# A change to a kernel

A Trainium2 kernel in Tile for eight cores. Each change is traced through the code before it is run; then its result is given, and at the end why.

## The reference

~~~python
import numpy as np
import jax
import jax.numpy as jnp
def _softmax(x, axis=-1):
    return jax.nn.softmax(x, axis=axis)
def _gelu(x):
    return jax.nn.gelu(x, approximate=True)
def _silu(x):
    return jax.nn.silu(x)
def _sigmoid(x):
    return jax.nn.sigmoid(x)
def _layernorm(x, axis=-1, eps=1e-5):
    m = jnp.mean(x, axis=axis, keepdims=True)
    v = jnp.var(x, axis=axis, keepdims=True)
    return (x - m) / jnp.sqrt(v + eps)
def _scatter_add(tgt, idx, src, axis=0):
    return tgt.at[idx].add(src)
def _segment_sum(src, seg, n):
    return jax.ops.segment_sum(src, seg, n)
kernel_name = 'mk_rec_standalone_d1_rec_eca47e'
def setup_float32(seed: int = 0):
    np.random.seed(seed)
    _w = jnp.asarray
    def _rec_inputs():
        import jax
        import jax.numpy as jnp
        _rk = jax.random.key(0)
        r_x = -0.000520686 + 1.00062 * jax.random.normal(jax.random.fold_in(_rk, 1), (4096, 32, 16), jnp.float32)
        return r_x
    r_x = _rec_inputs()
    def _L0_rec_setup():
        import jax, jax.numpy as jnp
        import numpy as np
        EPS = 1e-05
        ROWS, FIELDS, EMB = (4096, 32, 16)
        def _batchnorm(h, gamma, beta):
            mean = jnp.mean(h, axis=(0, 2), keepdims=True)
            var = jnp.var(h, axis=(0, 2), keepdims=True)
            return (h - mean) * jax.lax.rsqrt(var + EPS) * gamma[None, :, None] + beta[None, :, None]
        def _cin_layer(out, x, W, b, gamma, beta):
            r, _, e = x.shape
            h = jnp.einsum('rne,rfe->rnfe', out, x).reshape(r, -1, e)
            h = jnp.einsum('rce,oc->roe', h, W) + b[None, :, None]
            return _batchnorm(h, gamma, beta)
        key = jax.random.key(0)
        k = jax.random.split(key, 5)
        x = jax.random.normal(k[0], (ROWS, FIELDS, EMB), dtype=jnp.float32)
        W1 = jax.random.normal(k[1], (128, 1024), dtype=jnp.float32) * (1.0 / np.sqrt(1024))
        b1 = jax.random.normal(k[2], (128,), dtype=jnp.float32) * 0.01
        W2 = jax.random.normal(k[3], (128, 2048), dtype=jnp.float32) * (1.0 / np.sqrt(2048))
        b2 = jax.random.normal(k[4], (128,), dtype=jnp.float32) * 0.01
        g1 = jnp.ones((128,), jnp.float32)
        beta1 = jnp.zeros((128,), jnp.float32)
        g2 = jnp.ones((128,), jnp.float32)
        beta2 = jnp.zeros((128,), jnp.float32)
        return {'x': x, 'W1': W1, 'b1': b1, 'g1': g1, 'beta1': beta1, 'W2': W2, 'b2': b2, 'g2': g2, 'beta2': beta2}
    _L0_rec_all = _L0_rec_setup()
    _L0_rec_in = {k: v for k, v in _L0_rec_all.items() if k in ('W1', 'b1', 'g1', 'beta1', 'W2', 'b2', 'g2', 'beta2', )}
    del _L0_rec_all
    return {
        "r_x": r_x,
        "L0_rec_W1": _L0_rec_in["W1"],
        "L0_rec_b1": _L0_rec_in["b1"],
        "L0_rec_g1": _L0_rec_in["g1"],
        "L0_rec_beta1": _L0_rec_in["beta1"],
        "L0_rec_W2": _L0_rec_in["W2"],
        "L0_rec_b2": _L0_rec_in["b2"],
        "L0_rec_g2": _L0_rec_in["g2"],
        "L0_rec_beta2": _L0_rec_in["beta2"],
    }
def reference_float32(r_x, L0_rec_W1, L0_rec_b1, L0_rec_g1, L0_rec_beta1, L0_rec_W2, L0_rec_b2, L0_rec_g2, L0_rec_beta2):
    import jax
    import jax.numpy as jnp
    def _L0_rec_ref(x, W1, b1, g1, beta1, W2, b2, g2, beta2):
        import jax, jax.numpy as jnp
        import numpy as np
        EPS = 1e-05
        ROWS, FIELDS, EMB = (4096, 32, 16)
        def _batchnorm(h, gamma, beta):
            mean = jnp.mean(h, axis=(0, 2), keepdims=True)
            var = jnp.var(h, axis=(0, 2), keepdims=True)
            return (h - mean) * jax.lax.rsqrt(var + EPS) * gamma[None, :, None] + beta[None, :, None]
        def _cin_layer(out, x, W, b, gamma, beta):
            r, _, e = x.shape
            h = jnp.einsum('rne,rfe->rnfe', out, x).reshape(r, -1, e)
            h = jnp.einsum('rce,oc->roe', h, W) + b[None, :, None]
            return _batchnorm(h, gamma, beta)
        h1 = _cin_layer(x, x, W1, b1, g1, beta1)
        out, direct1 = (h1[:, :64], h1[:, 64:])
        direct2 = _cin_layer(out, x, W2, b2, g2, beta2)
        agg = jnp.concatenate([direct1, direct2], axis=1)
        return agg.sum(axis=-1)
    y = _L0_rec_ref(r_x, L0_rec_W1, L0_rec_b1, L0_rec_g1, L0_rec_beta1, L0_rec_W2, L0_rec_b2, L0_rec_g2, L0_rec_beta2)
    return y
def setup_inputs():
    return {k: jnp.asarray(v).astype(jnp.bfloat16) for k, v in setup_float32(0).items()}
def reference(**inputs):
    out = reference_float32(**{k: v.astype(jnp.float32) for k, v in inputs.items()})
    return jax.tree.map(lambda v: v.astype(jnp.bfloat16), out)
~~~

## The kernel

This version passes the check below.

~~~python
from concourse import mybir
import concourse.bass as bass
MARKS = (0, 1, 2, 3, 8, 12, 16)
GROUPS = [(0, 1, 3), (0, 4, 3), (1, 4, 3), (2, 4, 3), (4, 5, 1), (3, 4, 3)]
POOL_GROUP = 5
ALL = [list(range(8))]
EPS = 1e-5
NTOK = 65536.0
def input_shard_spec():
    return {"r_x": (("core_a", "core_b", "hbm"), None, None)}
def kernel(tc, ins, outs):
    nc = tc.nc
    bf, f32 = mybir.dt.bfloat16, mybir.dt.float32
    A = mybir.ActivationFunctionType
    O = mybir.AluOpType
    X = mybir.AxisListType.X
    E = mybir.EngineType
    x, out = ins["r_x"], outs[0]
    diffs = set([0])
    for i, j, n in GROUPS:
        for k in range(n):
            d = (MARKS[j + k] - MARKS[i]) % 32
            diffs.add(min(d, 32 - d))
    assert diffs == set(range(17))
    with (
        tc.sbuf_pool(name="cst", bufs=1) as cp,
        tc.sbuf_pool(name="wrk", bufs=1) as wp,
        tc.tile_pool(name="dr", bufs=1, space=bass.MemoryType.DRAM) as dp,
        tc.psum_pool(name="ps", bufs=1) as pp,
        tc.manual_schedule(engines={E.PE, E.DVE, E.Activation, E.Pool, E.SP}),
    ):
        early = tc.sbuf_pool(name="early", bufs=1)
        ep = early.__enter__()
        cnt = [0]
        def psum(shape, dtype, bank):
            cnt[0] += 1
            return pp.tile(shape, dtype, name=f"ps{cnt[0]}", offset=2048 * bank)
        def p1_tile():
            return ep.tile([128, 3, 512], bf, name="p1", tag="p1", bufs=7)
        def psq_tile():
            return ep.tile([128, 1, 512], bf, name="psq", tag="psq", bufs=2)
        spare = {"p1": [p1_tile()], "psq": [psq_tile()]}
        wz = ep.tile([128, 512], bf, name="wz")
        nc.vector.memset(wz[:], 0.0)
        def keep_warm(n, bank):
            pz = psum([128, 512], f32, bank)
            for _ in range(n):
                nc.tensor.matmul(pz[:], lhsT=wz[:, 0:128], rhs=wz[:], start=True, stop=True)
        xs = ep.tile([128, 4, 32, 16], bf, name="xs")
        xv = x.rearrange("(p a) f e -> p a (f e)", a=4)
        w1 = ep.tile([128, 1024], bf, name="w1")
        w2 = ep.tile([128, 2048], bf, name="w2")
        nc.sync.dma_start(out=xs[:, 0].rearrange("p f e -> p (f e)"), in_=xv[:, 0])
        nc.scalar.dma_start(out=w1[:], in_=ins["L0_rec_W1"][:, :])
        nc.scalar.dma_start(out=w2[:], in_=ins["L0_rec_W2"][:, :])
        nc.sync.dma_start(out=xs[:, 1:4].rearrange("p a f e -> p a (f e)"), in_=xv[:, 1:4])
        warm = cp.tile([128, 1], f32, name="warm")
        nc.vector.memset(warm[:], 1.0)
        nc.scalar.activation(out=warm[:], in_=warm[:], func=A.Sqrt)
        ident = cp.tile([128, 128], bf, name="ident")
        nc.gpsimd.memset(ident[:], 1.0)
        nc.gpsimd.affine_select(out=ident[:], in_=ident[:], compare_op=O.is_equal, fill=0.0, base=0,
                                pattern=[[-1, 128]], channel_multiplier=1)
        perm = ep.tile([128, 6, 4, 32], bf, name="perm")
        idq = ident[:].rearrange("p (q f) -> p q f", q=4)
        for n_, m in enumerate(MARKS[1:]):
            nc.vector.tensor_copy(out=perm[:, n_, :, 0 : 32 - m], in_=idq[:, :, m:32])
            nc.vector.tensor_copy(out=perm[:, n_, :, 32 - m : 32], in_=idq[:, :, 0:m])
        gb_raw = cp.tile([128, 4], bf, name="gb_raw")
        for k, nm in enumerate(("g1", "beta1", "g2", "beta2")):
            nc.sync.dma_start(out=gb_raw[:, k : k + 1], in_=ins["L0_rec_" + nm][:].unsqueeze(1))
        gd_raw = cp.tile([128, 2], bf, name="gd_raw")
        for h in range(2):
            for k, nm in enumerate(("g1", "beta1")):
                nc.sync.dma_start(out=gd_raw[64 * h : 64 * h + 64, k : k + 1], in_=ins["L0_rec_" + nm][64:128].unsqueeze(1))
        e16 = cp.tile([64, 128], f32, name="e16")
        nc.gpsimd.memset(e16[:], 0.0)
        for i in range(4):
            nc.gpsimd.affine_select(out=e16[:], in_=e16[:], compare_op=O.not_equal, fill=1.0, base=-16 * i,
                                    pattern=[[-1, 16], [0, 8]], channel_multiplier=1)
        mask4 = cp.tile([64, 4], f32, name="mask4")
        nc.gpsimd.memset(mask4[:], 1.0)
        nc.gpsimd.affine_select(out=mask4[:], in_=mask4[:], compare_op=O.is_ge, fill=0.0, base=0,
                                pattern=[[-16, 4]], channel_multiplier=1)
        nc.gpsimd.affine_select(out=mask4[:], in_=mask4[:], compare_op=O.is_ge, fill=0.0, base=15,
                                pattern=[[16, 4]], channel_multiplier=-1)
        m1 = cp.tile([8, 128], bf, name="m1")
        nc.gpsimd.memset(m1[:], 1.0)
        nc.gpsimd.affine_select(out=m1[:], in_=m1[:], compare_op=O.is_equal, fill=0.0, base=0,
                                pattern=[[0, 16], [1, 8]], channel_multiplier=-1)
        m2 = cp.tile([8, 4, 4, 4, 8], bf, name="m2")
        m2f = m2[:].rearrange("b j q g h -> b (j q g h)")
        nc.gpsimd.memset(m2[:], 0.0)
        for j in range(4):
            nc.gpsimd.memset(m2[:, j, :, j, :], -1.0 / NTOK)
        nc.gpsimd.affine_select(out=m2f, in_=m2f, compare_op=O.is_equal, fill=0.0, base=0,
                                pattern=[[0, 64], [1, 8]], channel_multiplier=-1)
        we = ep.tile([128, 48, 48], bf, name="we")
        w1v = w1[:].rearrange("o (u v) -> o u v", u=32)
        def wdiag(u0, v0):
            return bass.AP(we.tensor, 48 * u0 + v0, [list(we.ap[0]), [49, 32]])
        wslot, pairs = {}, [None] * 17
        n0 = 1
        for g, (i, j, n) in enumerate(GROUPS):
            for k in range(n):
                half = (MARKS[j + k] - MARKS[i]) % 32 == 16
                wslot[g, k] = 16 if half else n0
                pairs[wslot[g, k]] = (MARKS[i], MARKS[j + k])
                n0 += not half
        pairs[0] = (0, 0)
        rt = [ep.tile([128, 6, 512], bf, name=f"rt{a}") for a in range(4)]
        xt = cp.tile([128, 4, 512], bf, name="xt")
        w1t = ep.tile([128, 17, 128], bf, name="w1t")
        w2p = ep.tile([128, 4, 4, 128], bf, name="w2p")
        def xpose(dst, a):
            for k in range(4):
                for q in range(4):
                    nc.tensor.transpose(dst[32 * q : 32 * q + 32, 128 * k : 128 * k + 128], xs[:, a, :, 4 * k + q], ident[:])
        def rotmm(a, n, bank):
            t = psum([128, 512], f32, bank)
            nc.tensor.matmul(t[:], lhsT=perm[:, n].rearrange("p q f -> p (q f)"), rhs=xt[:, a], start=True, stop=True)
            return rt[a][:, n], t[:]
        psq0 = ep.tile([128, 1, 512], bf, name="psq0")
        keep_warm(5, 5)
        px = [psum([128, 1024], bf, b) for b in (7, 6)]
        xpose(px[0][:, 0:512], 0)
        nc.vector.tensor_copy(out=xt[:, 0], in_=px[0][:, 0:512])
        rots = [rotmm(0, n, n) for n in range(3)]
        xpose(px[1][:, 0:512], 1)
        rots.append(rotmm(0, 3, 3))
        nc.scalar.copy(out=rots[0][0], in_=rots[0][1])
        nc.scalar.copy(out=rots[1][0], in_=rots[1][1])
        rots.append(rotmm(0, 4, 0))
        nc.scalar.copy(out=rots[2][0], in_=rots[2][1])
        rots.append(rotmm(0, 5, 1))
        nc.vector.tensor_copy(out=we[:, 0:32, 0:32], in_=w1v)
        nc.vector.tensor_copy(out=we[:, 0:32, 32:48], in_=we[:, 0:32, 0:16])
        nc.vector.tensor_copy(out=we[:, 32:48], in_=we[:, 0:16])
        nc.vector.tensor_copy(out=xt[:, 1], in_=px[1][:, 0:512])
        xpose(px[1][:, 512:1024], 2)
        nc.vector.tensor_copy(out=xt[:, 2], in_=px[1][:, 512:1024])
        nc.scalar.copy(out=rots[3][0], in_=rots[3][1])
        nc.scalar.copy(out=rots[4][0], in_=rots[4][1])
        xd1 = [None] + [dp.tile([4, 64, 512], bf, name=f"xd1_{a}") for a in range(1, 4)]
        xd2 = [dp.tile([32, 4, 512], bf, name=f"xd2_{a}") for a in range(4)]
        def spread(a):
            for h in range(2):
                nc.sync.dma_start(out=xd1[a][:, 32 * h : 32 * h + 32], in_=xt[:, a])
        def rotate(a):
            nc.sync.dma_start(out=rt[a][:, 0:3], in_=bass.AP(xd1[a].tensor, 512, [[64 * 512, 4], [512, 32], [1, 1536]]))
            for m in (4, 5, 6):
                nc.sync.dma_start(out=rt[a][:, m - 1], in_=xd1[a][:, MARKS[m] : MARKS[m] + 32])
        def write2(a):
            if a < 3:
                nc.sync.dma_start(out=xd2[a][:].rearrange("f q t -> q f t"), in_=xt[:, a])
                return
            for g in range(2):
                nc.sync.dma_start(out=xd2[a][:].rearrange("f q t -> f (q t)").rearrange("f (g q t) -> g q f t", g=2, q=4)[g],
                                  in_=xt[:, a, 256 * g : 256 * g + 256])
        def rest_of_x():
            xpose(px[0][:, 512:1024], 3)
            nc.scalar.copy(out=xt[:, 3], in_=px[0][:, 512:1024])
            spread(3)
            rotate(2)
            rotate(3)
        spread(1)
        spread(2)
        rotate(1)
        write2(0)
        def xsrc(a, j):
            s = xd2[a][8 * j : 8 * j + 8]
            return s.rearrange("f q t -> f (q t)").unsqueeze(0).to_broadcast([16, 8, 2048])
        for b in range(4):
            pw = psum([128, 4, 128], f32, (4, 5, 6, 4)[b])
            for d in range(4 * b, 4 * b + 4):
                u, v = pairs[d]
                for n_, w_ in enumerate([(u, v), (v, u)] if d else [(0, 0)]):
                    for q in range(4):
                        nc.tensor.matmul(pw[32 * q : 32 * q + 32, d % 4], lhsT=wdiag(*w_), rhs=ident[:],
                                         start=n_ == 0, stop=n_ == (d > 0))
            nc.scalar.copy(out=w1t[:, 4 * b : 4 * b + 4], in_=pw[:])
            if b == 0:
                pw = psum([128, 128], bf, 2)
                for q in range(4):
                    nc.tensor.transpose(pw[32 * q : 32 * q + 32], wdiag(*pairs[16]), ident[:])
                nc.scalar.copy(out=w1t[:, 16], in_=pw[:])
                nc.scalar.activation(out=psq0[:, 0], in_=xt[:, 0], func=A.Square)
        stp = [[cp.tile([128, (11, 16)[l]], f32, name=f"stp{l}{k}") for k in range(2)] for l in range(2)]
        sdt = [cp.tile([128, 6], f32, name=f"sdt{k}") for k in range(2)]
        for l in range(2):
            nc.gpsimd.memset(stp[l][0][:], 0.0)
            nc.gpsimd.memset(stp[l][1][:], 0.0)
            nc.gpsimd.memset(stp[l][1][:, (10, 15)[l] : (11, 16)[l]], EPS / 8.0)
            nc.gpsimd.memset(sdt[l][:], 0.0)
        nc.gpsimd.memset(sdt[1][64:128, 4:5], EPS / 8.0)
        gd = cp.tile([128, 2], f32, name="gd")
        nc.gpsimd.tensor_copy(out=gd[:, 0:1], in_=gd_raw[:, 0:1])
        nc.gpsimd.tensor_scalar(out=gd[:, 1:2], in0=gd_raw[:, 1:2], scalar1=16.0, scalar2=None, op0=O.mult)
        dup = cp.tile([128, 64], bf, name="dup")
        nc.gpsimd.tensor_tensor(out=dup[:], in0=ident[:, 0:64], in1=ident[:, 64:128], op=O.add)
        gb = cp.tile([128, 4], f32, name="gb")
        nc.gpsimd.tensor_copy(out=gb[:], in_=gb_raw[:])
        bn = cp.tile([128, 2], f32, name="bn")
        for l in range(2):
            nc.gpsimd.tensor_scalar(out=bn[:, l : l + 1], in0=gb[:, 2 * l + 1 : 2 * l + 2], scalar1=NTOK, scalar2=None, op0=O.mult)
        b16 = cp.tile([128, 2], f32, name="b16")
        for l in range(2):
            nc.gpsimd.tensor_scalar(out=b16[:, l : l + 1], in0=gb[:, 2 * l + 1 : 2 * l + 2], scalar1=16.0, scalar2=None, op0=O.mult)
        bm = cp.tile([64, 4], f32, name="bm")
        nc.gpsimd.tensor_scalar(out=bm[:], in0=mask4[:], scalar1=bn[0:64, 0:1], scalar2=None, op0=O.mult)
        zs = {}
        def newz(l, a):
            zs[l, a] = wp.tile([128, 2048], bf, name="z", tag="z", bufs=7)
            return zs[l, a]
        def esum(z, dst, lo, n=2048):
            t = wp.tile([128, 1024], bf, name="tree", tag="tree", bufs=1)
            nc.vector.tensor_tensor(out=t[lo:, 0 : n // 2], in0=z[lo:, 0 : n // 2], in1=z[lo:, n // 2 : n], op=O.add)
            while n > 512:
                n //= 2
                nc.vector.tensor_tensor(out=t[lo:, 0 : n // 2], in0=t[lo:, 0 : n // 2], in1=t[lo:, n // 2 : n], op=O.add)
            nc.vector.tensor_tensor(out=dst, in0=t[lo:, 0:128], in1=t[lo:, 128:256], op=O.add)
        def src(a, m, n):
            return rt[a][:, m - 1 : m - 1 + n] if m else xt[:, a : a + 1]
        def sq(a):
            p = spare["psq"].pop() if spare["psq"] else psq_tile()
            nc.scalar.activation(out=p[:, 0], in_=src(a, 0, 1)[:, 0], func=A.Square)
            return p
        def prod(a, g):
            i, j, n = GROUPS[g]
            eng = nc.gpsimd if g == POOL_GROUP else nc.vector
            p = spare["p1"].pop() if spare["p1"] else p1_tile()
            in0 = src(a, i, 1)
            eng.tensor_tensor(out=p[:, 0:n], in0=in0.to_broadcast([128, n, 512]) if n > 1 else in0,
                              in1=src(a, j, n), op=O.mult)
            return p
        def l1mm(acc, p, d, k, first, last, half=None):
            for q in range(4):
                s = slice(32 * q, 32 * q + 32)
                if half is None:
                    nc.tensor.matmul(acc[q], lhsT=w1t[s, d, :], rhs=p[s, k, :], start=first, stop=last)
                    continue
                for g in range(2):
                    nc.tensor.matmul(acc[q][64 * g : 64 * g + 64, 256 * half : 256 * half + 256],
                                     lhsT=w1t[s, d, 64 * half : 64 * half + 64], rhs=p[s, k, 256 * g : 256 * g + 256],
                                     start=first, stop=last)
        def bank_sum(t, z, dst):
            nc.vector.tensor_scalar(out=z, in0=t, scalar1=1.0, scalar2=0.0, op0=O.mult, op1=O.add, accum_out=dst)
        def bank_id(t, z, dst):
            nc.scalar.activation(out=z, in_=t, func=A.Identity, accum_out=dst)
        def bank_sq(t, dst):
            n = t.shape[1]
            junk = cp.tile([128, 512], bf, name="junk", tag="junk", bufs=2)
            nc.scalar.activation(out=junk[:, 0:n], in_=t, func=A.Square, scale=1.0 / 256.0, accum_out=dst)
        hx, xx = {}, {}
        def load_x(a, j):
            xx[a, j] = wp.tile([128, 2048], bf, name="xx", tag="xx", bufs=8)
            nc.sync.dma_start(out=xx[a, j][:], in_=xsrc(a, j))
        def load_h(a, i):
            hx[a, i] = wp.tile([128, 2048], bf, name="hx", tag="hx", bufs=8)
            if a < 3:
                nc.sync.dma_start(out=hx[a, i][:],
                                  in_=zs[0, a][16 * i : 16 * i + 16, :].unsqueeze(1).to_broadcast([16, 8, 2048]))
                return
            for g in range(2):
                nc.sync.dma_start(out=hx[a, i][:, 1024 * g : 1024 * g + 1024],
                                  in_=zs[0, a][64 * g + 16 * i : 64 * g + 16 * i + 16, 0:1024].unsqueeze(1).to_broadcast([16, 8, 1024]))
        def load_xh(a, part=slice(0, 8)):
            for f, n in (((load_x, 0), (load_h, 0), (load_x, 1), (load_x, 2), (load_x, 3),
                          (load_h, 1), (load_h, 2), (load_h, 3))[part]):
                f(a, n)
        sqs = {0: psq0}
        for a in range(4):
            bank = 4 * (a % 2)
            if a < 2:
                acc = psum([128, 2048], f32, bank)
                accq = [acc[:, 512 * q : 512 * q + 512] for q in range(4)]
            else:
                accq = [psum([128, 512], f32, bank + q)[:] for q in range(4)]
            ps = {0: prod(a, 0)}
            if a == 0:
                nc.vector.tensor_copy(out=rots[5][0], in_=rots[5][1])
            ps[POOL_GROUP] = prod(a, POOL_GROUP)
            for g in range(1, 5):
                ps[g] = prod(a, g)
            nc.vector.tensor_copy(out=w2p[:, a].rearrange("o j (n f) -> o j n f", n=16),
                                  in_=w2[:, 512 * a : 512 * a + 512].rearrange("o (n j f) -> o j n f", n=16, j=4))
            half = 0 if a == 3 else None
            l1mm(accq, sqs[a], 0, 0, True, False, half)
            for g in range(6):
                for k in range(GROUPS[g][2]):
                    l1mm(accq, ps[g], wslot[g, k], k, False, g == 5 and k == 2, half)
                if (a, g) == (0, 0):
                    rest_of_x()
            if a < 3:
                sqs[a + 1] = sq(a + 1)
                z = newz(0, a)
            if a < 2:
                bank_id(acc[:], z[:], stp[0][0][:, a : a + 1])
                nc.scalar.activation(out=acc[:], in_=acc[:], func=A.Square, scale=1.0 / 256.0,
                                     accum_out=stp[0][1][:, a : a + 1])
            elif a == 2:
                acc2 = accq
        acc3, ps3 = accq, ps
        load_xh(0, slice(0, 6))
        early.__exit__(None, None, None)
        late = tc.tile_pool(name="late", bufs=1, reuse_waits="tile")
        lp = late.__enter__()
        rcv1 = lp.tile([128, 8, 256], bf, name="rcv1")
        rA = lp.tile([128, 8, 384], bf, name="rA")
        rB = lp.tile([128, 8, 128], bf, name="rB")
        ot = lp.tile([128, 8, 4, 192], bf, name="ot")
        P2 = {}
        def prod2(a, c):
            P2[a, c] = lp.tile([128, 2048], bf, name="p2", tag="p2", bufs=16)
            eng = nc.gpsimd if c % 4 == 3 and (a, c) not in ((0, 3), (3, 11), (3, 15)) or (a, c) == (0, 0) else nc.vector
            eng.tensor_tensor(out=P2[a, c][:], in0=hx[a, c // 4][:], in1=xx[a, c % 4][:], op=O.mult)
        z2, z3 = zs[0, 2], newz(0, 3)
        s2c = lambda k, q: stp[0][k][:, 2 + q : 3 + q]
        bank_id(acc2[0], z2[:, 0:512], s2c(0, 0))
        bank_sq(acc2[0], s2c(1, 0))
        bank_sq(acc2[1], s2c(1, 1))
        for q in (2, 3, 1):
            bank_sum(acc2[q], z2[:, 512 * q : 512 * q + 512], s2c(0, q))
        for q in (2, 3):
            bank_sq(acc2[q], s2c(1, q))
        prod2(0, 0)
        pw2 = psum([128, 4, 4, 128], bf, 0)
        for i in range(4):
            for j in range(4):
                nc.tensor.transpose(pw2[:, i, j], w2p[:, i, j], ident[:])
        psel = psum([128, 512], f32, 2)
        nc.tensor.matmul(psel[:], lhsT=m1[:], rhs=m2f, start=True, stop=True)
        sel = cp.tile([128, 4, 128], bf, name="sel")
        for q in range(4):
            bank_sum(acc3[q][:, 0:256], z3[:, 256 * q : 256 * q + 256], stp[0][0][:, 6 + q : 7 + q])
            r = (q + 2) % 4
            bank_sq(acc3[r][:, 0:256], stp[0][1][:, 6 + r : 7 + r])
        l1mm(acc3, sqs[3], 0, 0, True, False, 1)
        for g in range(6):
            for k in range(GROUPS[g][2]):
                l1mm(acc3, ps3[g], wslot[g, k], k, False, g == 5 and k == 2, 1)
        w2t = cp.tile([128, 4, 4, 128], bf, name="w2t")
        nc.scalar.copy(out=w2t[:].rearrange("p i j o -> p (i j o)"), in_=pw2[:].rearrange("p i j o -> p (i j o)"))
        nc.scalar.copy(out=sel[:].rearrange("p j f -> p (j f)"), in_=psel[:])
        def gather(dst, *parts):
            with tc.collective(replica_groups=ALL, shared_outs=[dst[:]], sems=1) as cc:
                (recv,) = cc.sems
                n = 0
                for o, i in parts:
                    n += cc.remote_dma_broadcast_einops(o, i, remote_sem=recv, repeat="R p f -> S p R f")
                cc.wait_inc(recv, n, acquire=[dst[:]])
        def stats_out(l):
            st = cp.tile([128, 2], f32, name=f"st{l}")
            sta = cp.tile([128, 2, 8, 2], f32, name=f"sta{l}")
            if l == 0:
                for k in range(2):
                    nc.vector.tensor_reduce(out=st[0:64, k : k + 1], in_=stp[l][k][0:64], op=O.add, axis=X)
                for k in range(2):
                    nc.vector.tensor_reduce(out=st[64:128, k : k + 1], in_=stp[l][k][64:128, 6:10], op=O.add, axis=X)
                gather(sta, (sta[0:64, 0], st[0:64]), (sta[0:64, 1], st[64:128]))
            else:
                for k in range(2):
                    nc.vector.tensor_reduce(out=st[:, k : k + 1], in_=stp[l][k][:], op=O.add, axis=X)
                gather(sta, (sta[:, 0], st[:]))
            return sta
        def stats_in(nm, sta, p, h):
            tot = cp.tile([128, 2], f32, name=f"tot{nm}")
            nc.vector.tensor_reduce(out=tot[p], in_=sta[p, 0:h].rearrange("p h r k -> p k (h r)"), op=O.add, axis=X)
            v = cp.tile([128, 2], f32, name=f"v{nm}")
            nc.vector.scalar_tensor_tensor(out=v[p, 0:1], in0=tot[p, 0:1], scalar=1.0 / NTOK / NTOK, in1=tot[p, 0:1],
                                           op0=O.mult, op1=O.mult)
            nc.vector.tensor_scalar(out=v[p, 0:1], in0=tot[p, 1:2], scalar1=v[p, 0:1], scalar2=EPS,
                                    op0=O.subtract, op1=O.max)
            nc.scalar.activation(out=v[p, 0:1], in_=v[p, 0:1], func=A.Sqrt)
            nc.vector.reciprocal(out=v[p, 1:2], in_=v[p, 0:1])
            return tot, v[p, 1:2]
        def affine(nm, tot, rstd, gam, bet16):
            ab = cp.tile([128, 3], f32, name=f"ab{nm}")
            nc.vector.tensor_scalar(out=ab[:, 2:3], in0=tot[:, 0:1], scalar1=-16.0 / NTOK, scalar2=None, op0=O.mult)
            nc.vector.tensor_scalar(out=ab[:, 0:1], in0=rstd, scalar1=gam, scalar2=None, op0=O.mult)
            nc.vector.scalar_tensor_tensor(out=ab[:, 1:2], in0=ab[:, 2:3], scalar=ab[:, 0:1], in1=bet16,
                                           op0=O.mult, op1=O.add)
            return ab
        sta = stats_out(0)
        prod2(0, 1)
        tot, rstd = stats_in("h", sta, slice(0, 64), 2)
        gate = dp.tile([64, 32], f32, name="gate")
        nc.sync.dma_start(out=gate[:], in_=sta[0:64].rearrange("p h r k -> p (h r k)"))
        load_xh(0, slice(6, 8))
        for a in range(1, 4):
            write2(a)
        load_xh(1)
        sn4 = cp.tile([64, 2, 4], f32, name="sn4")
        nc.vector.tensor_scalar(out=sn4[:, 0], in0=mask4[:], scalar1=rstd, scalar2=gb[0:64, 0:1], op0=O.mult, op1=O.mult)
        pe_ = psum([128, 8], f32, 3)
        nc.tensor.matmul(pe_[:, 0:4], lhsT=e16[:], rhs=sn4[:, 0], start=True, stop=True)
        nc.vector.scalar_tensor_tensor(out=sn4[:, 1], in0=sn4[:, 0], scalar=tot[0:64, 0:1], in1=bm[:], op0=O.mult, op1=O.subtract)
        pe2 = psum([128, 8], f32, 2)
        nc.tensor.matmul(pe2[:, 0:4], lhsT=e16[:], rhs=sn4[:, 1], start=True, stop=True)
        sc = cp.tile([128, 2, 4], f32, name="sc")
        w2s = cp.tile([128, 4, 4, 128], bf, name="w2s")
        w2n = cp.tile([128, 4, 4, 128], bf, name="w2n")
        for i in range(4):
            nc.vector.tensor_scalar(out=w2s[:, i], in0=w2t[:, i], scalar1=pe_[:, i : i + 1], scalar2=None, op0=O.mult)
        nc.scalar.copy(out=sc[:, 1], in_=pe2[:, 0:4])
        for i in range(4):
            nc.scalar.activation(out=w2n[:, i], in_=w2t[:, i], func=A.Copy, scale=sc[:, 1, i : i + 1])
        load_xh(2)
        load_xh(3)
        for q in range(4):
            bank_id(acc3[q][:, 256:512], z3[:, 1024 + 256 * q : 1280 + 256 * q], sdt[0][:, q : q + 1])
            bank_sq(acc3[q][:, 256:512], sdt[1][:, q : q + 1])
        for c in range(2, 16):
            prod2(0, c)
        vt = cp.tile([128, 128], bf, name="vt")
        ab_h = cp.tile([128, 1], f32, name="ab_h")
        d2a = cp.tile([128, 384], bf, name="d2a")
        d2b = cp.tile([128, 128], bf, name="d2b")
        def linear(accq, a, start, stop):
            for q in range(4):
                s = slice(32 * q, 32 * q + 32)
                nc.tensor.matmul(accq[q], lhsT=vt[s, :], rhs=xt[s, a, :], start=start, stop=stop)
        def chunk(accq, a, c, q, start, stop):
            nc.tensor.matmul(accq[q], lhsT=w2s[:, c // 4, c % 4, :],
                             rhs=P2[a, c][:, 512 * q : 512 * q + 512], start=start, stop=stop)
        def evac2(acc, a):
            z = newz(1, a)
            nc.scalar.activation(out=z[:], in_=acc[:], func=A.Identity, accum_out=stp[1][0][:, 3 + a : 4 + a])
            nc.scalar.activation(out=acc[:], in_=acc[:], func=A.Square, scale=1.0 / 256.0,
                                 accum_out=stp[1][1][:, 3 + a : 4 + a])
        acc = [psum([128, 512], f32, q) for q in range(4)]
        accq = [t[:] for t in acc]
        for c in range(3):
            for q in range(3):
                chunk(accq, 0, c, q, c == 0, False)
        for c in range(3):
            chunk(accq, 0, c, 3, c == 0, False)
        for c in range(3, 16):
            for q in range(4):
                chunk(accq, 0, c, q, False, False)
            if c == 9:
                pv = psum([128, 128], f32, 4)
                for k in range(16):
                    nc.tensor.matmul(pv[:], lhsT=sel[:, k % 4, :], rhs=w2n[:, k // 4, k % 4, :], start=k == 0, stop=k == 15)
                nc.scalar.copy(out=vt[:], in_=pv[:])
        linear(accq, 0, False, True)
        z = newz(1, 0)
        for q in range(4):
            bank_id(accq[q], z[:, 512 * q : 512 * q + 512], stp[1][0][:, q : q + 1])
            bank_sq(accq[q], stp[1][1][:, q : q + 1])
        std = cp.tile([128, 2], f32, name="std")
        for k in range(2):
            nc.vector.tensor_reduce(out=sdt[k][64:128, 5:6], in_=stp[0][k][64:128, 0:6], op=O.add, axis=X)
        for k in range(2):
            nc.vector.tensor_reduce(out=std[:, k : k + 1], in_=sdt[k][:], op=O.add, axis=X)
        for c in range(16):
            prod2(1, c)
        ov = out.rearrange("(r p a) c -> p r (a c)", r=8, p=128)
        for a in range(1, 4):
            if a < 3:
                acc = psum([128, 2048], f32, 4 * (a % 2))
                accq = [acc[:, 512 * q : 512 * q + 512] for q in range(4)]
            else:
                units = [(256 * u, 256) for u in range(7)] + [(1792, 128), (1920, 128)]
                acc3 = [psum([128, n], f32, (4 + b) % 8) for b, (lo, n) in enumerate(units)]
                accq = [t[:] for t in acc3]
            if a < 3:
                linear(accq, a, True, False)
            else:
                def unit_linear(us):
                    for u in us:
                        lo, n = units[u]
                        q, o = lo // 256 % 4, lo // 1024 * 256 + lo % 256
                        nc.tensor.matmul(accq[u], lhsT=vt[32 * q : 32 * q + 32, :], rhs=xt[32 * q : 32 * q + 32, 3, o : o + n],
                                         start=True, stop=False)
                def unit_chunk(u, c):
                    lo, n = units[u]
                    nc.tensor.matmul(accq[u], lhsT=w2s[:, c // 4, c % 4, :], rhs=P2[3, c][:, lo : lo + n],
                                     start=False, stop=c == 15)
                unit_linear(range(4))
            if a < 3:
                for c in range(16):
                    for q in range(4):
                        chunk(accq, a, c, q, False, c == 15)
                evac2(acc, a)
                for c in range(16):
                    if c == 6:
                        esum(zs[1, a - 1], d2a[:, 128 * (a - 1) : 128 * a], 0)
                    prod2(a + 1, c)
                if a == 1:
                    staD = cp.tile([128, 2, 8, 2], f32, name="staD")
                    gather(staD, *[(staD[o : o + 64, (64 - i) // 64], std[i : i + 64]) for o in (0, 64) for i in (0, 64)])
            else:
                esum(zs[1, 2], d2a[:, 256:384], 0)
                gather(rA, (rA[:], d2a[:]))
                totd, rstdd = stats_in("d", staD, slice(0, 128), 2)
                t1 = affine("d", totd, rstdd, gd[:, 0:1], gd[:, 1:2])
                d1 = cp.tile([128, 512], bf, name="d1")
                for b in range(3):
                    esum(zs[0, b], d1[64:128, 128 * b : 128 * b + 128], 64)
                esum(zs[0, 3][:, 1024:2048], d1[:, 384:512], 0, 1024)
                nc.vector.tensor_scalar(out=ab_h[:], in0=t1[:, 1:2], scalar1=0.5, scalar2=None, op0=O.mult)
                nc.vector.tensor_scalar(out=d1[64:128, 0:384], in0=d1[64:128, 0:384], scalar1=t1[64:128, 0:1],
                                        scalar2=t1[64:128, 1:2], op0=O.mult, op1=O.add)
                nc.vector.tensor_scalar(out=d1[:, 384:512], in0=d1[:, 384:512], scalar1=t1[:, 0:1], scalar2=ab_h[:],
                                        op0=O.mult, op1=O.add)
                snd1 = cp.tile([128, 256], bf, name="snd1")
                z = newz(1, 3)
                t = wp.tile([128, 1024], bf, name="tree", tag="tree", bufs=1)
                for u, (lo, n) in enumerate(units):
                    if u == 0:
                        for c in range(16):
                            for v in range(4):
                                unit_chunk(v, c)
                    if u == 4:
                        unit_linear(range(4, 9))
                    if u > 3:
                        for c in range(16):
                            unit_chunk(u, c)
                    if u == 6:
                        py = psum([128, 256], f32, 5)
                        for b in range(3):
                            nc.tensor.matmul(py[:, 64 * b : 64 * b + 64], lhsT=d1[64:128, 128 * b : 128 * b + 128],
                                             rhs=ident[64:128, 64:128], start=True, stop=True)
                        nc.tensor.matmul(py[:, 192:256], lhsT=d1[:, 384:512], rhs=dup[:], start=True, stop=True)
                        nc.scalar.copy(out=snd1[:], in_=py[:])
                        gather(rcv1, (rcv1[:], snd1[:]))
                        nc.gpsimd.tensor_copy(out=ot[:, :, :, 0:64], in_=rcv1[:].rearrange("p r (a c) -> p r a c", a=4))
                    bank_sum(acc3[u][:], z[:, lo : lo + n], stp[1][0][:, 6 + u : 7 + u])
                    bank_sq(acc3[u][:], stp[1][1][:, 6 + u : 7 + u])
                    if u == 8:
                        sta = stats_out(1)
                    w = n
                    d = z[:, lo : lo + n]
                    while w > 128:
                        w //= 2
                        e = t[:, 512 - w : 512]
                        nc.vector.tensor_tensor(out=e, in0=d[:, 0:w], in1=d[:, w : 2 * w], op=O.add)
                        d = e
                    if u == 0:
                        nc.vector.tensor_copy(out=t[:, 0:128], in_=d)
                    else:
                        nc.vector.tensor_tensor(out=d2b[:] if u == 8 else t[:, 0:128], in0=t[:, 0:128], in1=d, op=O.add)
        gather(rB, (rB[:], d2b[:]))
        tot, rstd = stats_in("2", sta, slice(0, 128), 1)
        s2 = affine("2", tot, rstd, gb[:, 2:3], b16[:, 1:2])
        bank = 0
        for r in range(8):
            for lo, hi in ((0, 2), (2, 4)) if r == 0 else ((0, 4),):
                ha = min(hi, 3)
                nc.vector.tensor_scalar(out=rA[:, r, 128 * lo : 128 * ha], in0=rA[:, r, 128 * lo : 128 * ha],
                                        scalar1=s2[:, 0:1], scalar2=s2[:, 1:2], op0=O.mult, op1=O.add)
                if hi == 4:
                    nc.vector.tensor_scalar(out=rB[:, r], in0=rB[:, r], scalar1=s2[:, 0:1], scalar2=s2[:, 1:2], op0=O.mult, op1=O.add)
                pt = psum([128, 4, 128], bf, (5 + bank % 4) % 8)
                bank += 1
                for a in range(lo, hi):
                    nc.tensor.transpose(pt[:, a], rA[:, r, 128 * a : 128 * a + 128] if a < 3 else rB[:, r], ident[:])
                nc.scalar.copy(out=ot[:, r, lo:hi, 64:192], in_=pt[:, lo:hi])
                nc.sync.dma_start(out=ov[:, r, 192 * lo : 192 * hi], in_=ot[:, r, lo:hi].rearrange("p a c -> p (a c)"))
        late.__exit__(None, None, None)
~~~

## The check

Each version is built for the chip and then run in the instruction-level simulator with its race detector on. The run must end, and the outputs must be finite and agree with the reference within bounds. A version can fail by a data race, a semaphore race, a deadlock, NaN or inf, wrong values, a read of memory that it has not written, or a refusal by the build. The simulator fills memory that was never written with NaN and refuses most reads of bytes that still belong to an earlier tile. Tile gives a tile its slot at its first write; tiles of one tag take their slots in the order in which the code first writes them, while other ready work may be reordered; a deadlock over slots is found when the kernel is built.

## Change 1, to the kernel above

~~~diff
--- before.py
+++ after.py
@@ -210,7 +210,7 @@
         nc.gpsimd.tensor_scalar(out=bm[:], in0=mask4[:], scalar1=bn[0:64, 0:1], scalar2=None, op0=O.mult)
         zs = {}
         def newz(l, a):
-            zs[l, a] = wp.tile([128, 2048], bf, name="z", tag="z", bufs=7)
+            zs[l, a] = wp.tile([128, 2048], bf, name="z", tag="z", bufs=6)
             return zs[l, a]
         def esum(z, dst, lo, n=2048):
             t = wp.tile([128, 1024], bf, name="tree", tag="tree", bufs=1)
@@ -291,8 +291,9 @@
                     l1mm(accq, ps[g], wslot[g, k], k, False, g == 5 and k == 2, half)
                 if (a, g) == (0, 0):
                     rest_of_x()
+            for b in {0: (1, 2), 1: (3,)}.get(a, ()):
+                sqs[b] = sq(b)
             if a < 3:
-                sqs[a + 1] = sq(a + 1)
                 z = newz(0, a)
             if a < 2:
                 bank_id(acc[:], z[:], stp[0][0][:, a : a + 1])
@@ -339,6 +340,11 @@
         for g in range(6):
             for k in range(GROUPS[g][2]):
                 l1mm(acc3, ps3[g], wslot[g, k], k, False, g == 5 and k == 2, 1)
+        raw = cp.tile([128, 4, 64], f32, name="raw")
+        pr = psum([128, 3, 64], f32, 1)
+        for b in range(3):
+            for e in range(16):
+                nc.tensor.matmul(pr[:, b], lhsT=zs[0, b][:, 128 * e : 128 * e + 128], rhs=ident[:, 64:128], start=e == 0, stop=e == 15)
         w2t = cp.tile([128, 4, 4, 128], bf, name="w2t")
         nc.scalar.copy(out=w2t[:].rearrange("p i j o -> p (i j o)"), in_=pw2[:].rearrange("p i j o -> p (i j o)"))
         nc.scalar.copy(out=sel[:].rearrange("p j f -> p (j f)"), in_=psel[:])
@@ -374,11 +380,11 @@
             nc.scalar.activation(out=v[p, 0:1], in_=v[p, 0:1], func=A.Sqrt)
             nc.vector.reciprocal(out=v[p, 1:2], in_=v[p, 0:1])
             return tot, v[p, 1:2]
-        def affine(nm, tot, rstd, gam, bet16):
+        def affine(nm, tot, rstd, gam, bet16, p=slice(0, 128)):
             ab = cp.tile([128, 3], f32, name=f"ab{nm}")
-            nc.vector.tensor_scalar(out=ab[:, 2:3], in0=tot[:, 0:1], scalar1=-16.0 / NTOK, scalar2=None, op0=O.mult)
-            nc.vector.tensor_scalar(out=ab[:, 0:1], in0=rstd, scalar1=gam, scalar2=None, op0=O.mult)
-            nc.vector.scalar_tensor_tensor(out=ab[:, 1:2], in0=ab[:, 2:3], scalar=ab[:, 0:1], in1=bet16,
+            nc.vector.tensor_scalar(out=ab[p, 2:3], in0=tot[p, 0:1], scalar1=-16.0 / NTOK, scalar2=None, op0=O.mult)
+            nc.vector.tensor_scalar(out=ab[p, 0:1], in0=rstd, scalar1=gam, scalar2=None, op0=O.mult)
+            nc.vector.scalar_tensor_tensor(out=ab[p, 1:2], in0=ab[p, 2:3], scalar=ab[p, 0:1], in1=bet16,
                                            op0=O.mult, op1=O.add)
             return ab
         sta = stats_out(0)
@@ -405,6 +411,7 @@
         nc.scalar.copy(out=sc[:, 1], in_=pe2[:, 0:4])
         for i in range(4):
             nc.scalar.activation(out=w2n[:, i], in_=w2t[:, i], func=A.Copy, scale=sc[:, 1, i : i + 1])
+        nc.scalar.copy(out=raw[:, 0:3], in_=pr[:])
         load_xh(2)
         load_xh(3)
         for q in range(4):
@@ -413,7 +420,12 @@
         for c in range(2, 16):
             prod2(0, c)
         vt = cp.tile([128, 128], bf, name="vt")
-        ab_h = cp.tile([128, 1], f32, name="ab_h")
+        vt3 = cp.tile([128, 128], bf, name="vt3")
+        nc.gpsimd.memset(vt3[:], 0.0)
+        ones = cp.tile([128, 128], f32, name="ones")
+        nc.gpsimd.memset(ones[:], 1.0)
+        dg = cp.tile([128, 2, 64], f32, name="dg")
+        nc.gpsimd.memset(dg[:], 0.0)
         d2a = cp.tile([128, 384], bf, name="d2a")
         d2b = cp.tile([128, 128], bf, name="d2b")
         def linear(accq, a, start, stop):
@@ -443,6 +455,11 @@
                 for k in range(16):
                     nc.tensor.matmul(pv[:], lhsT=sel[:, k % 4, :], rhs=w2n[:, k // 4, k % 4, :], start=k == 0, stop=k == 15)
                 nc.scalar.copy(out=vt[:], in_=pv[:])
+                nc.scalar.copy(out=vt3[96:128], in_=pv[96:128])
+                pr = psum([128, 64], f32, 5)
+                for e in range(8):
+                    nc.tensor.matmul(pr[:], lhsT=z3[:, 1024 + 128 * e : 1152 + 128 * e], rhs=dup[:], start=e == 0, stop=e == 7)
+                nc.scalar.copy(out=raw[:, 3], in_=pr[:])
         linear(accq, 0, False, True)
         z = newz(1, 0)
         for q in range(4):
@@ -482,29 +499,33 @@
                 for c in range(16):
                     for q in range(4):
                         chunk(accq, a, c, q, False, c == 15)
+                    if (a, c) == (2, 13):
+                        pb = psum([128, 2, 64], f32, 4)
+                        nc.tensor.matmul(pb[:].rearrange("p k c -> p (k c)"), lhsT=ones[:], rhs=dg[:].rearrange("p k c -> p (k c)"),
+                                         start=True, stop=True)
                 evac2(acc, a)
                 for c in range(16):
                     if c == 6:
                         esum(zs[1, a - 1], d2a[:, 128 * (a - 1) : 128 * a], 0)
+                    if (a, c) == (2, 2):
+                        totd, rstdd = stats_in("d", staD, slice(64, 128), 2)
+                        abd = affine("d", totd, rstdd, gd[64:128, 0:1], gd[64:128, 1:2], slice(64, 128))
+                        for k in range(2):
+                            nc.vector.tensor_scalar(out=dg[64:128, k], in0=ident[64:128, 64:128], scalar1=abd[64:128, k : k + 1],
+                                                    scalar2=None, op0=O.mult)
                     prod2(a + 1, c)
                 if a == 1:
                     staD = cp.tile([128, 2, 8, 2], f32, name="staD")
-                    gather(staD, *[(staD[o : o + 64, (64 - i) // 64], std[i : i + 64]) for o in (0, 64) for i in (0, 64)])
+                    gather(staD, (staD[64:128, 0], std[64:128]), (staD[64:128, 1], std[0:64]))
             else:
                 esum(zs[1, 2], d2a[:, 256:384], 0)
                 gather(rA, (rA[:], d2a[:]))
-                totd, rstdd = stats_in("d", staD, slice(0, 128), 2)
-                t1 = affine("d", totd, rstdd, gd[:, 0:1], gd[:, 1:2])
-                d1 = cp.tile([128, 512], bf, name="d1")
-                for b in range(3):
-                    esum(zs[0, b], d1[64:128, 128 * b : 128 * b + 128], 64)
-                esum(zs[0, 3][:, 1024:2048], d1[:, 384:512], 0, 1024)
-                nc.vector.tensor_scalar(out=ab_h[:], in0=t1[:, 1:2], scalar1=0.5, scalar2=None, op0=O.mult)
-                nc.vector.tensor_scalar(out=d1[64:128, 0:384], in0=d1[64:128, 0:384], scalar1=t1[64:128, 0:1],
-                                        scalar2=t1[64:128, 1:2], op0=O.mult, op1=O.add)
-                nc.vector.tensor_scalar(out=d1[:, 384:512], in0=d1[:, 384:512], scalar1=t1[:, 0:1], scalar2=ab_h[:],
-                                        op0=O.mult, op1=O.add)
                 snd1 = cp.tile([128, 256], bf, name="snd1")
+                s4 = snd1[:].rearrange("p (a c) -> p a c", a=4)
+                nc.vector.tensor_tensor(out=raw[:], in0=raw[:], in1=pb[:, 0:1].to_broadcast([128, 4, 64]), op=O.mult)
+                nc.vector.tensor_tensor(out=s4, in0=raw[:], in1=pb[:, 1:2].to_broadcast([128, 4, 64]), op=O.add)
+                gather(rcv1, (rcv1[:], snd1[:]))
+                nc.gpsimd.tensor_copy(out=ot[:, :, :, 0:64], in_=rcv1[:].rearrange("p r (a c) -> p r a c", a=4))
                 z = newz(1, 3)
                 t = wp.tile([128, 1024], bf, name="tree", tag="tree", bufs=1)
                 for u, (lo, n) in enumerate(units):
@@ -513,19 +534,12 @@
                             for v in range(4):
                                 unit_chunk(v, c)
                     if u == 4:
-                        unit_linear(range(4, 9))
+                        unit_linear(range(4, 8))
+                    if u == 8:
+                        nc.tensor.matmul(accq[8], lhsT=vt3[:], rhs=xt[:, 3, 384:512], start=True, stop=False)
                     if u > 3:
                         for c in range(16):
                             unit_chunk(u, c)
-                    if u == 6:
-                        py = psum([128, 256], f32, 5)
-                        for b in range(3):
-                            nc.tensor.matmul(py[:, 64 * b : 64 * b + 64], lhsT=d1[64:128, 128 * b : 128 * b + 128],
-                                             rhs=ident[64:128, 64:128], start=True, stop=True)
-                        nc.tensor.matmul(py[:, 192:256], lhsT=d1[:, 384:512], rhs=dup[:], start=True, stop=True)
-                        nc.scalar.copy(out=snd1[:], in_=py[:])
-                        gather(rcv1, (rcv1[:], snd1[:]))
-                        nc.gpsimd.tensor_copy(out=ot[:, :, :, 0:64], in_=rcv1[:].rearrange("p r (a c) -> p r a c", a=4))
                     bank_sum(acc3[u][:], z[:, lo : lo + n], stp[1][0][:, 6 + u : 7 + u])
                     bank_sq(acc3[u][:], stp[1][1][:, 6 + u : 7 + u])
                     if u == 8:
~~~

### Trace

1. The hunks, in order:
 - `newz`: tag "z" goes from 7 slots to 6.
 - L1 loop: `sq(1)` and `sq(2)` now follow a=0, and `sq(3)` follows a=1 (tag "psq", 2 slots).
 - After the second half of the L1 matmuls: `raw` f32 and `pr` [128,3,64] f32 at bank 1, with 48 matmuls.
 - `affine`: gains a partition slice `p`.
 - After `w2n`: scalar copy of `pr` into `raw[:, 0:3]`.
 - New `vt3`, `ones`, `dg` with gpsimd memsets; `ab_h` goes.
 - c == 9 of the a=0 chunks: `vt3[96:128]`, a second `pr` at bank 5, `raw[:, 3]`.
 - a=2: `pb` at bank 4 from `ones` and `dg` inside the chunk loop; stats, affine and `dg` writes inside the `prod2` loop; `staD` holds only partitions 64 to 127.
 - a=3: `d1` and its sums go; `snd1` comes from `raw` and `pb`; the `rcv1` gather moves earlier.
 - Unit 8 uses `vt3` at u == 8; `py` goes.

2. z slots. First writes run z(0,0), (0,1), (0,2), (0,3), (1,0), (1,1), (1,2), (1,3). With six slots, (1,2) takes the bytes of (0,0) and (1,3) those of (0,1). Does any reader of the old tiles come later? The `esum(zs[0, b], ...)` lines at a=3 are gone. The remaining readers are the `load_h` DMAs and the 48 `pr` matmuls, all written before the a=0 chunks, while (1,2) is first written in `evac2` of a=2. `esum(zs[1, a - 1])` reads only (1,0) to (1,2). The smaller pool holds.

3. psq slots. `sq(1)` pops the spare tile (slot 0), `sq(2)` makes a tile (slot 1), and `sq(3)` needs slot 0. The reader of `sq(1)` is `l1mm(accq, sqs[1], ...)` at a=1, written before `sq(3)`. `xt[:, 3]` is written in `rest_of_x` at (0,0), before `sq(3)`. ScalarE waits on PE there, and the a=1 matmuls need nothing that follows `sq(3)`. Closed.

4. First `pr`, bank 1. `pw2` is [128,4,4,128] bf16, 4096 bytes from bank 0, so it covers banks 0 and 1. Its only reader, `nc.scalar.copy(out=w2t...)`, is written after the `pr` matmuls. Is that a cycle? `pr` gets its bytes at its first write, so PE stalls until `pw2` is released. The ScalarE work ahead of the w2t copy is `bank_sq(acc3[r][:, 0:256])` and older, which needs PE work issued before `pr`. The copy itself needs the transposes, also before `pr`. So ScalarE reaches the copy without `pr`, and PE goes on. The `raw[:, 0:3]` copy precedes the a=0 chunks that take bank 1 again.

5. `pr` contents. For b, sixteen blocks: e=0 takes columns 0:128, e=7 takes 896:1024, e=15 takes 1920:2048. The output is [128 columns, 64 channels], the sum over e of rows 64 to 127, the transposed form of the old `esum`. All of `zs[0, 0..2]` is written earlier by `bank_id` and `bank_sum`. start is at e=0 and stop at e=15, one group after another in the bank; the three groups use disjoint columns and each closes before the next opens, so the clearing of bits that the Trainium skill's PSUM page describes harms no open sum.

6. Second `pr`, bank 5. Bank 5 held `acc3[1]`, whose last readers (`bank_id` and `bank_sq` on columns 256:512) are written earlier. `z3[:, 1024:2048]` is filled by those `bank_id` calls. e=0 reads 1024:1152 and e=7 reads 1920:2048. `dup` adds the two partition halves, so `raw[:, 3]` is also a sum over 16 embeddings. Right.

7. `vt3` and unit 8. (1920,128) gives q=3 and o=256+128=384, so the old operands were partitions 96 to 127 of `vt` and `xt[:, 3, 384:512]`. `vt3` is zero below 96 and holds `pv[96:128]` above; `xt` is finite, so the full-height product is the same. Bank 4 is free of unit 0 by then.

8. `staD`. The two parts fill `[64:128, 0]` from `std[64:128]` and `[64:128, 1]` from `std[0:64]`. `stats_in("d", staD, slice(64, 128), 2)` and `affine` touch only 64 to 127, so the unwritten half is never read. `gd` is built over all partitions. Closed.

9. `pb` and `dg`: who writes `dg` before the matmul reads it? The a=2 iteration runs in this order. First the chunk loop, c = 0 to 15, with at c=13 `nc.tensor.matmul(pb[:]..., lhsT=ones[:], rhs=dg[:]...)`. Then `evac2(acc, 2)`. Then a separate `for c in range(16)` loop, with at c=2 `stats_in`, `affine` and `nc.vector.tensor_scalar(out=dg[64:128, k], ...)`. The c=13 of the first loop therefore precedes the c=2 of the second. The a=1 iteration runs neither condition. The only earlier writer of `dg` is `nc.gpsimd.memset(dg[:], 0.0)`. Tile derives its dependences from the written order, so the later VectorE write is ordered behind the matmul's read rather than ahead of it. The matmul multiplies ones by zeros, and `pb` is 0 in all 128 columns.

10. The consequence. At a=3, `raw` becomes raw × 0 = 0 and `s4` becomes 0 + 0 = 0. `snd1` is all zeros on every core, the `rcv1` gather carries zeros, and `ot[:, :, :, 0:64]` is zero. The reference has direct1 there: normalised values summed over 16 embeddings, far from zero. No later line computes `pb` again. 64 of every 192 output columns are finite and wrong.

11. Could something stop the run earlier? `pb` sits in bank 4 and is read by VectorE at a=3, after `unit_linear(range(4))` writes unit 0 in the same bank. PE stalls there until the two `tensor_tensor` lines. VectorE's path to them is `prod2(3, c)`, whose slots are freed by a=2 chunks already issued, `stats_in("d", ...)`, `affine` and the `dg` writes, which need `staD` and the Sqrt that ScalarE issues after `evac2(2)`, `esum(zs[1, 1])`, which needs `evac2(1)`, and `esum(zs[1, 2])`, which needs `evac2(2)`. None needs unit 0, so no cycle. `pb` at c=13 needs `evac2(1)` finished, and that needs only a=1 chunks. The `raw` operations take one PSUM input each, which the Trainium skill's PSUM page allows for VectorE. The float32 matmul writes 128 columns, 512 bytes.

12. Weighing. The zero `pb` is certain on every schedule, since written order fixes which `dg` the matmul sees. It is initialised memory, so neither NaN nor an unwritten read arises, and the read and write are ordered, so no race. The bank stalls in steps 4 and 11 are the only lesser doubts, and they trace without a cycle. The forecast is a run that ends with finite, wrong direct1 columns.

Verdict before the run: it gives wrong values (chance of passing: 4 in 100).

### Result

The version gave wrong values.

~~~text
AssertionError: relative error 5.772075e-01 > 2e-2
assert 0.5772074682288566 < 0.02
~~~

## Trying a fix

Steps 9 and 10 found it: `pb` is computed from a zero `dg`. Zeros in 64 of 192 columns of similar size predict an error near the square root of 1/3, 0.577, as reported against 0.02. Filling `dg` just before that matmul keeps `pb` at c=13.

~~~diff
--- before.py
+++ after.py
@@ -501,4 +501,9 @@
                         chunk(accq, a, c, q, False, c == 15)
                     if (a, c) == (2, 13):
+                        totd, rstdd = stats_in("d", staD, slice(64, 128), 2)
+                        abd = affine("d", totd, rstdd, gd[64:128, 0:1], gd[64:128, 1:2], slice(64, 128))
+                        for k in range(2):
+                            nc.vector.tensor_scalar(out=dg[64:128, k], in0=ident[64:128, 64:128], scalar1=abd[64:128, k : k + 1],
+                                                    scalar2=None, op0=O.mult)
                         pb = psum([128, 2, 64], f32, 4)
                         nc.tensor.matmul(pb[:].rearrange("p k c -> p (k c)"), lhsT=ones[:], rhs=dg[:].rearrange("p k c -> p (k c)"),
@@ -508,10 +513,4 @@
                     if c == 6:
                         esum(zs[1, a - 1], d2a[:, 128 * (a - 1) : 128 * a], 0)
-                    if (a, c) == (2, 2):
-                        totd, rstdd = stats_in("d", staD, slice(64, 128), 2)
-                        abd = affine("d", totd, rstdd, gd[64:128, 0:1], gd[64:128, 1:2], slice(64, 128))
-                        for k in range(2):
-                            nc.vector.tensor_scalar(out=dg[64:128, k], in0=ident[64:128, 64:128], scalar1=abd[64:128, k : k + 1],
-                                                    scalar2=None, op0=O.mult)
                     prod2(a + 1, c)
                 if a == 1:
~~~

The matmul at c=13 now reads the filled diagonals, so `pb` carries scale and shift. The new risk is a wait: PE waits for VectorE and the Sqrt, which need `staD`. Its senders need only a=1 chunks and `prod2(2, c)`, and `prod2(3, c)` and `evac2(acc, 2)` come later in written order, so no cycle arises. No tile is added. An error matching a zeroed third leaves little room for a second fault. Chance of passing: 92 in 100.

The patched version passed the check.

The pass confirms that filling `dg` before the c=13 matmul mends the values and that no second fault fails the check; the patched version was not run on a chip. The patch cures the fault and keeps the change. VectorE now meets the wait for `staD` before `prod2(3, 0)`, not after `prod2(3, 1)`. The fill could also stand at the head of the a=2 iteration.

## Why change 1 failed

A tile read returns what the writes above it in the written order left there: Tile derives its dependences from that order, so a later fill is held behind the read. Before the change, `stats_in`, `affine` and the `d1` lines all stood above the `py` matmuls that read their result. A chip would be harmed too: the program itself multiplies by zeros in an order that its own dependences enforce.

The trace in hindsight. The forecast was right. Step 9 decided it by setting the two `c` loops of a=2 in order, and step 10 followed the zeros to the output; both hold. The result settles that the build accepts the failing version and that its run ends without a reported cycle, so the stall doubts of steps 4 and 11 are closed for the simulator. The patched version moves only the fill and passes, which bears out that the trace left no second fault unnamed that the check can see.

To carry over. When a change places a producer and its consumer apart, here under conditions in two loops of one iteration, list both in written order, and ask what the buffer holds at the consumer if only its memset came before.
